# A change to a kernel

A Trainium2 kernel in Tile for eight cores. Each change is traced through the code before it is run; then its result is given, and at the end why.

## The reference

~~~python
import numpy as np
import jax
import jax.numpy as jnp
def _softmax(x, axis=-1):
    return jax.nn.softmax(x, axis=axis)
def _gelu(x):
    return jax.nn.gelu(x, approximate=True)
def _silu(x):
    return jax.nn.silu(x)
def _sigmoid(x):
    return jax.nn.sigmoid(x)
def _layernorm(x, axis=-1, eps=1e-5):
    m = jnp.mean(x, axis=axis, keepdims=True)
    v = jnp.var(x, axis=axis, keepdims=True)
    return (x - m) / jnp.sqrt(v + eps)
def _scatter_add(tgt, idx, src, axis=0):
    return tgt.at[idx].add(src)
def _segment_sum(src, seg, n):
    return jax.ops.segment_sum(src, seg, n)
kernel_name = 'mk_conv_preact_d2_conv_nchw32_5022cd'
def setup_float32(seed: int = 0):
    np.random.seed(seed)
    _w = jnp.asarray
    def _rec_inputs():
        import jax
        import jax.numpy as jnp
        _gk = jax.random.key(0)
        x = -0.000125 + 0.9999 * jax.random.normal(jax.random.fold_in(_gk, 1), (16, 32, 256, 256), jnp.float32)
        return x
    x = _rec_inputs()
    def _L0_conv_setup():
        import jax, jax.numpy as jnp
        import numpy as np
        MODES_H, MODES_W = (32, 32)
        IN_CH, OUT_CH = (32, 32)
        def dht2d(x, is_inverse=False):
            X = jnp.fft.fft2(x)
            h = X.real - X.imag
            if is_inverse:
                h = h / (x.shape[-2] * x.shape[-1])
            return h
        def flip_periodic(x):
            for ax in (-2, -1):
                x = jnp.roll(jnp.flip(x, axis=ax), 1, axis=ax)
            return x
        key = jax.random.key(0)
        k1, k2, k3 = jax.random.split(key, 3)
        init_std = (2.0 / (IN_CH + OUT_CH)) ** 0.5
        x = jax.random.normal(k1, (16, IN_CH, 256, 256), dtype=jnp.float32)
        weight = init_std * jax.random.normal(k2, (IN_CH, OUT_CH, 2 * MODES_H, 2 * MODES_W), dtype=jnp.float32)
        bias = init_std * jax.random.normal(k3, (OUT_CH, 1, 1), dtype=jnp.float32)
        return {'x': x, 'weight': weight, 'bias': bias}
    _L0_conv_all = _L0_conv_setup()
    _L0_conv_in = {k: v for k, v in _L0_conv_all.items() if k in ('weight', 'bias', )}
    del _L0_conv_all
    def _L1_conv_setup():
        import jax, jax.numpy as jnp
        import numpy as np
        from jax import lax
        EPS = 1e-05
        def _binarize_act(x):
            c = jnp.clip(x, -1.0, 1.0)
            return c + lax.stop_gradient(jnp.sign(x) - c)
        def _binarize_weight(w):
            wb = jnp.sign(jnp.sign(w) + 0.01)
            return w + lax.stop_gradient(wb - w)
        key = jax.random.key(0)
        k1, k2, k3, k4 = jax.random.split(key, 4)
        N, Cin, Cout, H, W = (16, 32, 32, 256, 256)
        return {'x': jax.random.normal(k1, (N, Cin, H, W), dtype=jnp.float32), 'weight': jax.random.normal(k2, (Cout, Cin, 3, 3), dtype=jnp.float32), 'gamma': jnp.ones((Cout,), dtype=jnp.float32), 'beta': jnp.zeros((Cout,), dtype=jnp.float32), 'running_mean': jax.random.normal(k3, (Cout,), dtype=jnp.float32) * 0.1, 'running_var': jax.random.uniform(k4, (Cout,), dtype=jnp.float32) + 0.5}
    _L1_conv_all = _L1_conv_setup()
    _L1_conv_in = {k: v for k, v in _L1_conv_all.items() if k in ('weight', 'gamma', 'beta', 'running_mean', 'running_var', )}
    del _L1_conv_all
    return {
        "x": x,
        "L0_conv_weight": _L0_conv_in["weight"],
        "L0_conv_bias": _L0_conv_in["bias"],
        "L1_conv_weight": _L1_conv_in["weight"],
        "L1_conv_gamma": _L1_conv_in["gamma"],
        "L1_conv_beta": _L1_conv_in["beta"],
        "L1_conv_running_mean": _L1_conv_in["running_mean"],
        "L1_conv_running_var": _L1_conv_in["running_var"],
    }
def reference_float32(x, L0_conv_weight, L0_conv_bias, L1_conv_weight, L1_conv_gamma, L1_conv_beta, L1_conv_running_mean, L1_conv_running_var):
    import jax
    import jax.numpy as jnp
    def _L0_conv_ref(x, weight, bias):
        import jax, jax.numpy as jnp
        import numpy as np
        MODES_H, MODES_W = (32, 32)
        IN_CH, OUT_CH = (32, 32)
        def dht2d(x, is_inverse=False):
            X = jnp.fft.fft2(x)
            h = X.real - X.imag
            if is_inverse:
                h = h / (x.shape[-2] * x.shape[-1])
            return h
        def flip_periodic(x):
            for ax in (-2, -1):
                x = jnp.roll(jnp.flip(x, axis=ax), 1, axis=ax)
            return x
        b, c, h, w = x.shape
        X = dht2d(x)
        Xr = flip_periodic(X)
        ch, cw = (h // 2, w // 2)
        sl_h = slice(ch - MODES_H, ch + MODES_H)
        sl_w = slice(cw - MODES_W, cw + MODES_W)
        Xc = X[:, :, sl_h, sl_w]
        Xrc = Xr[:, :, sl_h, sl_w]
        kernel = weight
        kernel_rev = flip_periodic(weight)
        x_even = (Xc + Xrc) * 0.5
        x_odd = (Xc - Xrc) * 0.5
        total = jnp.einsum('bixy,ioxy->boxy', x_even, kernel) + jnp.einsum('bixy,ioxy->boxy', x_odd, kernel_rev)
        pw_l = (w - 2 * MODES_W) // 2
        pw_r = pw_l + int(w % 2 == 1)
        ph_l = (h - 2 * MODES_H) // 2
        ph_r = ph_l + int(h % 2 == 1)
        total = jnp.pad(total, ((0, 0), (0, 0), (ph_l, ph_r), (pw_l, pw_r)))
        out = dht2d(total, is_inverse=True)
        out = out + bias
        return out
    def _L1_conv_ref(x, weight, gamma, beta, running_mean, running_var):
        import jax, jax.numpy as jnp
        import numpy as np
        from jax import lax
        EPS = 1e-05
        def _binarize_act(x):
            c = jnp.clip(x, -1.0, 1.0)
            return c + lax.stop_gradient(jnp.sign(x) - c)
        def _binarize_weight(w):
            wb = jnp.sign(jnp.sign(w) + 0.01)
            return w + lax.stop_gradient(wb - w)
        xb = _binarize_act(x)
        wb = _binarize_weight(weight)
        out = lax.conv_general_dilated(xb, wb, window_strides=(1, 1), padding=((1, 1), (1, 1)), dimension_numbers=('NCHW', 'OIHW', 'NCHW'))
        inv = gamma / jnp.sqrt(running_var + EPS)
        out = out * inv[None, :, None, None] + (beta - running_mean * inv)[None, :, None, None]
        return jax.nn.relu(out)
    def _gn(v, G=16, eps=1e-5):
        B_, C_, H_, W_ = v.shape
        g = v.reshape(B_, G, C_ // G, H_, W_)
        m = jnp.mean(g, axis=(2, 3, 4), keepdims=True)
        s = jnp.var(g, axis=(2, 3, 4), keepdims=True)
        return ((g - m) / jnp.sqrt(s + eps)).reshape(v.shape)
    def _ln_c(v, eps=1e-6):
        m = jnp.mean(v, axis=1, keepdims=True)
        s = jnp.var(v, axis=1, keepdims=True)
        return (v - m) / jnp.sqrt(s + eps)
    def _ln_t(v, eps=1e-5):
        m = jnp.mean(v, axis=-1, keepdims=True)
        s = jnp.var(v, axis=-1, keepdims=True)
        return (v - m) / jnp.sqrt(s + eps)
    def _to_tokens(v):
        B_, C_, H_, W_ = v.shape
        return v.reshape(B_, C_, H_ * W_).transpose(0, 2, 1)
    def _from_tokens(t, like):
        B_, C_, H_, W_ = like.shape
        return t.transpose(0, 2, 1).reshape(B_, C_, H_, W_)
    x = x + _L0_conv_ref(_gn(x), L0_conv_weight, L0_conv_bias)
    x = x + _L1_conv_ref(_gn(x), L1_conv_weight, L1_conv_gamma, L1_conv_beta, L1_conv_running_mean, L1_conv_running_var)
    return x
_drawn_inputs = setup_float32
def setup_float32(seed=0):
    import zlib
    import numpy as np
    out = dict(_drawn_inputs(seed))
    spreads = {'L1_conv_gamma': (1.0, 0.2), 'L1_conv_beta': (0.0, 0.8)}
    factors = {'L1_conv_running_mean': 8.0}
    for name, (base, spread) in spreads.items():
        noise = np.random.default_rng([zlib.crc32(name.encode()), seed]).standard_normal(out[name].shape)
        drawn = base * np.exp(spread * noise) if base else spread * noise
        out[name] = jnp.asarray(drawn.astype(out[name].dtype))
    for name, factor in factors.items():
        out[name] = (out[name] * factor).astype(out[name].dtype)
    return out
def setup_inputs():
    return {k: jnp.asarray(v).astype(jnp.bfloat16) for k, v in setup_float32(0).items()}
def reference(**inputs):
    out = reference_float32(**{k: v.astype(jnp.float32) for k, v in inputs.items()})
    return jax.tree.map(lambda v: v.astype(jnp.bfloat16), out)
~~~

## The kernel

This version passes the check below.

~~~python
import numpy as np
import concourse.bass as bass
from concourse import mybir
from concourse.libnrt import (
    PhysicalAddress,
    get_dma_mask_from_physical,
    logical_to_physical_core_id,
)
F16 = mybir.dt.float16
BF = mybir.dt.bfloat16
F32 = mybir.dt.float32
ACT = mybir.ActivationFunctionType
ALU = mybir.AluOpType
AX = mybir.AxisListType
G8 = [list(range(8))]
RING = 10
CREDIT = 2
def input_shard_spec():
    return {}
def _tables():
    n = 256
    ang = 2.0 * np.pi / n
    def cos(k):
        k = np.asarray(k) % n
        q = np.round(np.cos(ang * k) * 2.0**40) / 2.0**40
        return q
    def sin(k):
        return cos(np.asarray(k) - 64)
    f = 96 + np.arange(64)
    h = np.arange(128)
    a = np.zeros((128, 2, 128))
    at = 8 * (np.arange(64) // 8) + 2 * (np.arange(64) % 4) + np.arange(64) // 4 % 2
    for t in range(2):
        a[:, t, :64] = cos(np.outer(h + 128 * t, f[at]))
        a[:, t, 64:] = sin(np.outer(h + 128 * t, f[at]))
    a[:, :, 96] = 1.0
    b = np.zeros((128, 2, 2, 128))
    for t in range(2):
        c, s = cos(np.outer(h + 128 * t, f)), sin(np.outer(h + 128 * t, f))
        b[:, 0, t, :64], b[:, 0, t, 64:] = c, s
        b[:, 1, t, :64], b[:, 1, t, 64:] = -s, c
    b /= 16.0
    p = np.arange(64)
    fu = 96 + 8 * ((p % 32) // 4) + 4 * (p // 32) + p % 4
    row = (np.arange(256) - 9) % 256
    d = np.stack([cos(np.outer(fu, row)), sin(np.outer(fu, row))], axis=1) / 16.0
    w = np.arange(256)
    c, s = cos(np.outer(f, w)), sin(np.outer(f, w))
    e = np.concatenate([c + s, c - s], axis=0) / 16.0
    return (x.astype(np.float16) for x in (a, b, d, e))
def kernel(tc, ins, outs):
    nc = tc.nc
    x, wt_in = ins["x"], ins["L0_conv_weight"]
    out = outs[0]
    ta, tb, td, te = _tables()
    ch = np.arange(128) % 32
    gmask = (ch[:, None] // 2 == np.arange(16)[None, :]).astype(np.float32)
    pairm = 0.5 * (np.arange(32)[:, None] // 2 == ch[None, :] // 2).astype(np.float32)
    ta_d = nc.inline_tensor(ta, name="tab_a")
    tb_d = nc.inline_tensor(tb, name="tab_b")
    td_d = nc.inline_tensor(td, name="tab_d")
    te_d = nc.inline_tensor(te, name="tab_e")
    id_d = nc.inline_tensor(np.eye(128, dtype=np.float32), name="tab_id")
    gm_d = nc.inline_tensor(gmask, name="tab_gm")
    rep_d = nc.inline_tensor((np.arange(32)[:, None] == ch[None, :]).astype(np.float16), name="tab_rep")
    pm_d = nc.inline_tensor(pairm, name="tab_pm")
    with (
        tc.sbuf_pool(name="const", bufs=1) as cp,
        tc.sbuf_pool(name="work", bufs=1) as wp,
        tc.psum_pool(name="ps", bufs=1) as pp,
    ):
        A = cp.tile([128, 2, 128], F16, name="A")
        B = cp.tile([128, 2, 2, 128], F16, name="B")
        D = cp.tile([64, 2, 256], F16, name="D")
        E = cp.tile([128, 256], F16, name="E")
        idf = cp.tile([128, 128], F32, name="idf")
        idb = cp.tile([128, 128], BF, name="idb")
        gm = cp.tile([128, 16], F32, name="gm")
        pm = cp.tile([32, 128], F32, name="pm")
        ones = cp.tile([128, 128], F32, name="ones")
        rep = cp.tile([32, 128], F16, name="rep")
        tiny = cp.tile([128, 1], F32, name="tiny")
        nc.scalar.dma_start(out=A[:], in_=ta_d[:])
        nc.scalar.dma_start(out=idf[:], in_=id_d[:])
        nc.vector.memset(ones[:], 1.0)
        nc.scalar.activation(tiny[:], ones[:, 0:1], ACT.Sqrt)
        pair = cp.tile([128, 2, 4, 1024], BF, name="pair")
        land = [
            [cp.tile([128, 4, 1024], BF, name=f"land{d}{h}")[:] if h == 0 or d < 2 else pair[:, d - 2] for h in range(2)]
            for d in range(4)
        ]
        W = cp.tile([128, 32, 256], BF, name="W")
        XM = cp.tile([128, 2, 8, 2, 128], F16, name="XM")
        XR = cp.tile([128, 6144 + 2], BF, name="XR")
        SA = cp.tile([128, RING, 258], BF, name="SA")
        SB = cp.tile([128, RING, 258], BF, name="SB")
        for eo in range(2):
            nc.gpsimd.memset(XM[64 * eo : 64 * eo + 32, 1], 0.0)
            nc.gpsimd.memset(XM[64 * eo + 32 : 64 * eo + 64, 0], 0.0)
        for S in (SA, SB):
            nc.gpsimd.memset(S[:, :, 0:1], 0.0)
            nc.gpsimd.memset(S[:, :, 257:258], 0.0)
        gate = [None]
        def set_gate():
            gate[0] = nc.cur_bb.bb.instructions[-1].name
        def hold(inst):
            tc.add_manual_dep(
                inst.ins, gate[0],
                mybir.DependencyInfo(mybir.DependencyClass.Sync, mybir.DependencyReason.DATA),
                reason="loads behind the exchange",
            )
        xh_tiles = {}
        pid_s = nc.sync.partition_id()
        pid_p = nc.gpsimd.partition_id()
        xb = [x[bass.ds(pid_s + 8 * b, 1)] for b in range(2)]
        xp = [x[bass.ds(pid_p + 8 * b, 1)] for b in range(2)]
        prm = cp.tile([32, 5 + 288], BF, name="prm")
        def load_xh(b, k, held=False):
            t = wp.tile([128, 8, 256], BF, name="xh", tag="x4", bufs=7)
            ld = nc.sync.dma_start(
                out=t[:],
                in_=xb[b][:, 4 * k : 4 * k + 4].rearrange("o c (t p) w -> p (o c t) w", p=128),
            )
            if held:
                hold(ld)
            xh_tiles[b, k] = t
        raw = pair[:].rearrange("p d a (o m) -> p (d a o) m", m=256)
        def load_w():
            def src(r, n):
                return wt_in[:, :, bass.ds(r, n), :].rearrange("i o u v -> i o (u v)")
            nc.sync.dma_start(out=raw[96:128], in_=src(57 - pid_s * 8, 4))
            nc.sync.dma_start(out=raw[64:96, :, 0:192], in_=src(61 - pid_s * 8, 3))
            nc.sync.dma_start(out=raw[64:96, :, 192:256], in_=src((64 - pid_s * 8) % 64, 1))
            for par in range(2):
                nc.sync.dma_start(out=W[32 * par : 32 * par + 32], in_=src(pid_s * 8 + 4 * par, 4))
        def flip_w():
            rv = raw[64:128].rearrange("p o (u v) -> p o u v", v=64)
            wv = W[64:128].rearrange("p o (u v) -> p o u v", v=64)
            nc.vector.tensor_copy(wv[:, :, :, 0], rv[:, :, ::-1, 0])
            for uu in range(4):
                nc.vector.tensor_copy(wv[:, :, uu, 1:64], rv[:, :, 3 - uu, 63:0:-1])
        def load_rows(t, b, g0, n, held=False, eng=None):
            xr = (xp if eng else xb)[b].rearrange("o c (g r) w -> r (o c) g w", r=4)
            eng = eng or nc.sync
            for q in range(1, 4):
                ld = eng.dma_start(out=t[32 * q : 32 * q + 32], in_=xr[q - 1][:, g0 : g0 + n])
                if held and q == 1:
                    hold(ld)
            if g0 == 0:
                eng.dma_start(out=t[0:32, 1:n], in_=xr[3][:, 0 : n - 1])
                eng.dma_start(out=t[0:32, 0:1], in_=xr[3][:, 63:64])
            else:
                eng.dma_start(out=t[0:32], in_=xr[3][:, g0 - 1 : g0 + n - 1])
        xa = {}
        staged = nc.dram_tensor("staged", (16, 128, 2048), BF, kind="Internal")
        def stage_rows(c):
            with tc.If(pid_p == 1):
                xr = x[8 * (c // 8)].rearrange("c (g r) w -> r c g w", r=4)
                g0 = 8 * (c % 8)
                for q in range(4):
                    dst = staged[c, 32 * q : 32 * q + 32].rearrange("p (g w) -> p g w", w=256)
                    if q:
                        nc.gpsimd.dma_start(out=dst, in_=xr[q - 1][:, g0 : g0 + 8])
                    elif g0:
                        nc.gpsimd.dma_start(out=dst, in_=xr[3][:, g0 - 1 : g0 + 7])
                    else:
                        nc.gpsimd.dma_start(out=dst[:, 1:8], in_=xr[3][:, 0:7])
                        nc.gpsimd.dma_start(out=dst[:, 0:1], in_=xr[3][:, 63:64])
        def edge_tile(b, us):
            xa[b, us] = wp.tile([128, 2, 256], BF, name="xw", tag="xw", bufs=3)
            return xa[b, us]
        def load_above(b, held=False):
            load_rows(edge_tile(b, -1), b, 62, 2, held)
        def keep_first(b):
            nc.vector.tensor_copy(edge_tile(b, 32)[:], xa[b, 0][:, 0:2])
        def load_xa(b, c, eng=None):
            s = 2048 * ((8 * b + c) % 3)
            xa[b, c] = XR[:, s : s + 2048].rearrange("p (g w) -> p g w", w=256)
            load_rows(xa[b, c], b, 8 * c, 8, eng=eng)
        def relayed_xa(b, c):
            with tc.If(pid_p > 0):
                load_xa(b, c, nc.gpsimd)
            return xa[b, c].rearrange("p g w -> p (g w)")
        names = ["L0_conv_bias", "L1_conv_gamma", "L1_conv_beta", "L1_conv_running_mean", "L1_conv_running_var"]
        def load_params():
            nc.scalar.dma_start(out=gm[:], in_=gm_d[:])
            nc.scalar.dma_start(out=B[:], in_=tb_d[:])
            with nc.allow_non_contiguous_dma(reason="small parameter loads"):
                for j, nm in enumerate(names):
                    ap = ins[nm][:]
                    ap = ap.rearrange("c a b -> c (a b)") if len(ap.shape) == 3 else ap.unsqueeze(1)
                    nc.gpsimd.dma_start(out=prm[:, j : j + 1], in_=ap)
                nc.gpsimd.dma_start(
                    out=prm[:, 5:].rearrange("i (o k) -> i o k", k=9),
                    in_=ins["L1_conv_weight"].rearrange("o i a b -> i o (a b)"),
                )
            nc.gpsimd.dma_start(out=pm[:], in_=pm_d[:])
            nc.gpsimd.dma_start(out=rep[:], in_=rep_d[:])
            nc.gpsimd.dma_start(out=D[:], in_=td_d[:])
            nc.gpsimd.dma_start(out=E[:], in_=te_d[:])
        vf = cp.tile([128, 5], F32, name="vf")
        sh = cp.tile([128, 6], F32, name="sh")
        bias, gam, bet, mu, var_ = (vf[:, j : j + 1] for j in range(5))
        t0, inv, svec, nS, bs, bd = (sh[:, j : j + 1] for j in range(6))
        ws = cp.tile([128, 9, 32], F16, name="ws")
        LW = cp.tile([128, 6, 3, 32], F16, name="LW")
        def prep_params():
            v = nc.vector
            nc.gpsimd.memset(LW[:], 0.0)
            sg = wp.tile([128, 9, 32], F16, name="sg", tag="junk", bufs=1)
            v.tensor_copy(idb[:], idf[:])
            pps = pp.tile([128, 293], F32, name="pps", tag="g", bufs=1)
            nc.tensor.matmul(pps[:], rep[:], prm[:], start=True, stop=True)
            v.tensor_copy(vf[:], pps[:, 0:5])
            v.tensor_scalar(
                sg[:], pps[:, 5:].rearrange("p (o k) -> p k o", k=9), 0.0, 2.0, ALU.is_ge, ALU.mult
            )
            v.tensor_scalar(t0, var_, 1e-5, None, ALU.add)
            nc.scalar.activation(t0, t0, ACT.Sqrt)
            v.reciprocal(t0, t0)
            v.tensor_tensor(inv, t0, gam, ALU.mult)
            v.tensor_tensor(t0, mu, inv, ALU.mult)
            v.tensor_tensor(svec, bet, t0, ALU.subtract)
            v.tensor_scalar(nS, svec, -1.0, 0.0, ALU.mult, ALU.add)
            v.tensor_tensor(bs, bias, svec, ALU.add)
            dg = cp.tile([32, 32], F32, name="dg")
            v.tensor_scalar(dg[:], idf[0:32, 0:32], sh[0:32, 1:2], None, ALU.mult)
            return sg, dg
        def finish_params(sg, dg):
            v = nc.vector
            ips = pp.tile([128, 33], F32, name="ips", tag="g", bufs=1)
            nc.tensor.matmul(ips[:, 0:32], ones[0:32, :], dg[:], start=True, stop=True)
            nc.tensor.matmul(ips[:, 32:33], pm[:], vf[0:32, 0:1], start=True, stop=True)
            v.tensor_tensor(bd, bias, ips[:, 32:33], ALU.subtract)
            v.scalar_tensor_tensor(
                ws[:], sg[:], -1.0, ips[:, 0:32].unsqueeze(1).to_broadcast([128, 9, 32]), ALU.add, ALU.mult
            )
        def prep_weights():
            taps = [
                {3: 0, 0: 1, 1: 2},
                {0: 0, 1: 1, 2: 2},
                {1: 0, 2: 1, 3: 2},
                {2: 0, 3: 1, 0: 2},
                {1: 1, 2: 2},
                {3: 0, 0: 1},
            ]
            for v, m in enumerate(taps):
                for q, kh in m.items():
                    nc.gpsimd.tensor_copy(
                        LW[32 * q : 32 * q + 32, v], ws[32 * q : 32 * q + 32, 3 * kh : 3 * kh + 3]
                    )
        Tt, Pt, sts = {}, {}, {}
        SQ = {0: ["ad", "dd", "ad", "pd", "ad", "pd", "ad", "dp"], 1: ["pp"] + ["pd"] * 7}
        def stage1(b, k):
            if k == 0:
                Tt[b] = wp.tile([128, 2, 128, 32], F16, name="T", tag="T", bufs=1)
                Pt[b] = wp.tile([128, 2, 16], F32, name="P", tag="P", bufs=2)
            T, P = Tt[b], Pt[b]
            xt = xh_tiles[b, k]
            tp, gr = [], {}
            for e, sq in enumerate(SQ[b][k]):
                g = 2 * k + e
                if sq == "d":
                    junk = wp.tile([128, 1024], BF, name="junk", tag="x1s", bufs=3)
                    xs = xt[:, 4 * e : 4 * e + 4, :].rearrange("p a w -> p (a w)")
                    nc.vector.scalar_tensor_tensor(
                        junk[:], xs, 1.0, xs, ALU.mult, ALU.mult, accum_out=P[:, 1, g : g + 1]
                    )
            for e, sq in enumerate(SQ[b][k]):
                g = 2 * k + e
                tps = pp.tile([128, 2, 2, 128], F32, name="tps", tag="a", bufs=3)
                blks = [
                    (im, w, t, xt[:, 2 * (2 * e + im) + t, 128 * w : 128 * w + 128])
                    for im in range(2) for w in range(2) for t in range(2)
                ]
                for im, w, t, blk in blks:
                    nc.tensor.matmul(tps[:, im, w, :], blk, A[:, t, :], start=t == 0, stop=t == 1)
                if sq == "p":
                    gram = pp.tile([128, 128], F32, name="gram", tag="g", bufs=1)
                    for n, (_, _, _, blk) in enumerate(blks):
                        nc.tensor.matmul(gram[:], blk, blk, start=n == 0, stop=n == 7)
                nc.scalar.activation(
                    T[:, :, :, 2 * g : 2 * g + 2].rearrange("p w u i -> p i w u"),
                    tps[:], ACT.Copy, scale=1.0 / 16.0,
                )
                if sq == "a":
                    junk = wp.tile([128, 1024], BF, name="junk", tag="x1s", bufs=3)
                    xs = xt[:, 4 * e : 4 * e + 4, :].rearrange("p a w -> p (a w)")
                    nc.scalar.activation(junk[:], xs, ACT.Square, accum_out=P[:, 1, g : g + 1])
                if sq == "p":
                    junk = wp.tile([128, 128], F32, name="junk", tag="junk", bufs=1)
                    nc.vector.scalar_tensor_tensor(
                        junk[:], gram[:], 1.0, idf[:], ALU.mult, ALU.mult, accum_out=P[:, 1, g : g + 1]
                    )
                nc.vector.tensor_reduce(P[:, 0, g : g + 1], tps[:, :, :, 96], AX.XY, ALU.add)
        def stats(b):
            P = Pt[b]
            junk = wp.tile([128, 128], F32, name="junk", tag="junk", bufs=1)
            jf = junk[:, 0:16]
            sps = pp.tile([128, 2, 16], F32, name="sps", tag="g", bufs=1)
            nc.tensor.matmul(
                sps[:].rearrange("p a g -> p (a g)"), ones[:], P[:].rearrange("p a g -> p (a g)"),
                start=True, stop=True,
            )
            st = wp.tile([128, 6], F32, name="st", tag="st", bufs=2)
            for s in range(2):
                nc.vector.scalar_tensor_tensor(
                    jf, sps[:, s, :], 1.0 / 131072.0, gm[:], ALU.mult, ALU.mult, accum_out=st[:, s : s + 1]
                )
            nc.vector.tensor_tensor(st[:, 2:3], st[:, 0:1], st[:, 0:1], ALU.mult)
            nc.vector.tensor_tensor(st[:, 3:4], st[:, 1:2], st[:, 2:3], ALU.subtract)
            nc.vector.tensor_scalar(st[:, 3:4], st[:, 3:4], 0.0, 1e-5, ALU.max, ALU.add)
            nc.scalar.activation(st[:, 4:5], st[:, 3:4], ACT.Sqrt)
            nc.vector.reciprocal(st[:, 4:5], st[:, 4:5])
            sts[b] = st
        def sign_bias(b):
            st = sts[b]
            nc.vector.tensor_tensor(st[:, 5:6], bd, st[:, 0:1], ALU.subtract)
        def stage2(b):
            T = Tt[b]
            Fq = wp.tile([128, 2, 8, 2, 64], F16, name="Fq", tag="FM", bufs=1)
            def part(t, mid=None):
                last = t == 3
                fps = pp.tile([128, 2, 2, 128], F32, name="fps", tag="g" if last else "a", bufs=1 if last else 3)
                for s2 in range(2):
                    if s2 and mid:
                        mid()
                    for j in range(2):
                        for n, (cs, w) in enumerate([(0, 0), (0, 1), (1, 0), (1, 1)]):
                            u0 = 64 * cs + 8 * (2 * t + s2) + 4 * j
                            nc.tensor.matmul(
                                fps[:, s2, j, :], T[:, w, u0 : u0 + 4, :].rearrange("p u i -> p (u i)"),
                                B[:, cs, w, :], start=n == 0, stop=n == 3,
                            )
                return fps
            def evac(t, fps):
                rstd = sts[b][:, 4:5]
                o = Fq[:, :, 2 * t : 2 * t + 2].rearrange("p e s j v -> p (s j) e v")
                i = fps[:].rearrange("p s j (e v) -> p (s j) e v", v=64)
                if t % 2:
                    nc.scalar.activation(o, i, ACT.Identity, scale=rstd)
                else:
                    nc.vector.tensor_scalar(o, i, rstd, None, ALU.mult)
            fps0 = part(0, lambda: stats(b))
            nc.vector.memset(T[:, :, 96, :], 0.0)
            fps1 = part(1)
            evac(0, fps0)
            fps2 = part(2)
            fps3 = part(3)
            evac(1, fps1)
            evac(2, fps2)
            evac(3, fps3)
            return Fq
        def a2a_in(cc, sem, Fq):
            n = 0
            for par in range(2):
                for eo in range(2):
                    p0 = 64 * eo + 32 * par
                    n += cc.remote_dma_broadcast_einops(
                        XM[p0 : p0 + 32, par],
                        Fq[64 * par : 64 * par + 64, eo].rearrange("p s j v -> p s (j v)"),
                        remote_sem=sem, rearrange="R (c i) S m -> S i R c m", sizes={"c": 2},
                    )
            return n
        mps = {}
        def mix_banks(b):
            for k in range(4):
                mps[k] = pp.tile([128, 16, 32], F32, name="mps", tag="xc"[k // 2], bufs=2)
                nc.vector.memset(mps[k][:], 0.0)
        def mix(b):
            M = wp.tile([128, 4, 16, 32], F16, name="M", tag="FM", bufs=1)
            XMv = XM[:].rearrange("p a r c m -> p (a r) c m")
            for k in range(4):
                for v4 in range(16):
                    for vq in range(4):
                        v = 16 * vq + v4
                        nc.tensor.matmul(
                            mps[k][32 * vq : 32 * vq + 16, v4, :],
                            XMv[:, :, k // 2, 64 * (k % 2) + v], W[:, :, 64 * k + v],
                            start=True, stop=True, tile_position=(0, 32 * vq),
                        )
                if k % 2:
                    nc.scalar.activation(M[:, k], mps[k][:], ACT.Copy)
                else:
                    nc.vector.tensor_copy(M[:, k], mps[k][:])
            return M
        def a2a_out(cc, sem, M, Tin):
            n = 0
            for vq in range(4):
                n += cc.remote_dma_broadcast_einops(
                    Tin[:, vq, :],
                    M[32 * vq : 32 * vq + 16].rearrange("p k v o -> p k (v o)"),
                    remote_sem=sem, rearrange="R (p S) k m -> S (p R k) m", sizes={"p": 2, "k": 4},
                )
            return n
        Tvs, Gs = {}, {}
        def keep_warm(t, n):
            wps = pp.tile([128, 512], F32, name="wps", tag="g", bufs=1)
            for _ in range(n):
                nc.tensor.matmul(wps[:], idb[:], t[:, 0:2, :].rearrange("p a w -> p (a w)"), start=True, stop=True)
        def untangle(b, Tin):
            Tv = wp.tile([64, 32, 64], F16, name="Tv", tag="FM", bufs=1)
            for vq in range(4):
                o = Tv[:, :, 16 * vq : 16 * vq + 16].rearrange("p o v -> p v o")
                i = Tin[:, vq].rearrange("p (v o) -> p v o", o=32)
                if vq % 2:
                    nc.scalar.activation(o, i, ACT.Copy)
                else:
                    nc.vector.tensor_copy(o, i)
            Tvs[b] = Tv
            Gs[b] = wp.tile([128, 256, 32], F16, name="G", tag="T" if b else "G", bufs=1)
        def inverse1(b, h0, n):
            Tv, G = Tvs[b], Gs[b]
            hs = slice(h0, h0 + n)
            for o8 in range(4):
                gps = pp.tile([128, 8, 64], F32, name="gps", tag="a", bufs=3)
                for oi in range(8):
                    for cs in range(2):
                        nc.tensor.matmul(
                            gps[64 * cs : 64 * cs + 64, oi, 0:n], Tv[:, 8 * o8 + oi, :], D[:, cs, hs],
                            start=True, stop=True, tile_position=(0, 64 * cs),
                        )
                dst = G[:, hs, 8 * o8 : 8 * o8 + 8].rearrange("p h c -> p c h")
                if o8 % 2:
                    nc.scalar.activation(dst, gps[:, :, 0:n], ACT.Copy)
                else:
                    nc.vector.tensor_copy(dst, gps[:, :, 0:n])
        x1s_t = {}
        late = []
        def sign_unit(b, us):
            st, G = sts[b], Gs[b]
            pos = 2 * (us + 1) % RING
            ur = us % 32
            if us < 0:
                xt = xa[b, -1][:]
            elif us == 32:
                xt = xa[b, 32][:]
            else:
                xt = xa[b, us // 4][:, 2 * (us % 4) : 2 * (us % 4) + 2, :]
            first = b == 0 and us < 2
            xps = pp.tile([128, 2, 256], F32, name="xps", tag="a" if first else "x", bufs=3 if first else 2)
            nc.tensor.matmul(xps[:], idb[:], xt, start=True, stop=False, skip_group_check=True)
            for s in range(2):
                g = (2 * ur + s + 2) % 64
                nc.tensor.matmul(
                    xps[:, s, :], G[:, 4 * g : 4 * g + 4, :].rearrange("p h c -> p (h c)"), E[:],
                    start=False, stop=True, skip_group_check=True,
                )
            nc.scalar.activation(SA[:, pos : pos + 2, 1:257], xps[:], ACT.Sign, bias=st[:, 5:6])
            if 0 <= us < 32:
                late.append((us, xps))
                while late and not first:
                    v, ps = late.pop(0)
                    x1s = wp.tile([128, 2, 256], F32, name="x1s", tag="x1s", bufs=3)
                    nc.scalar.activation(x1s[:], ps[:], ACT.Identity, bias=bs)
                    x1s_t[b, v] = x1s
            nc.vector.tensor_copy(SB[64:128, pos : pos + 2, 1:257], SA[64:128, pos : pos + 2, 1:257])
            if pos == 0:
                nc.vector.tensor_copy(SB[0:64, RING - 1, 1:257], SA[0:64, 0, 1:257])
                nc.vector.tensor_copy(SB[0:64, 0, 1:257], SA[0:64, 1, 1:257])
            else:
                nc.vector.tensor_copy(SB[0:64, pos - 1 : pos + 1, 1:257], SA[0:64, pos : pos + 2, 1:257])
        def conv_unit(b, u, ost, so):
            pos = 2 * (u + 1) % RING
            prv = (pos - 1) % RING
            cps = pp.tile([128, 2, 256], F32, name="cps", tag="c", bufs=2)
            def mm(qo, var, kw, rhs, dst, start, stop):
                nc.tensor.matmul(
                    dst, LW[:, var, kw, :], rhs, start=start, stop=stop, tile_position=(0, 32 * qo),
                )
            jobs = []
            for qo in range(4):
                o = cps[32 * qo : 32 * qo + 32]
                if qo in (1, 2):
                    parts = [(qo, SA, pos, 2, o)]
                    if qo == 1 and u == 0:
                        parts = [(4, SA, pos, 1, o[:, 0:1]), (1, SA, pos + 1, 1, o[:, 1:2])]
                elif qo == 3:
                    parts = [(3, SB, pos, 2, o)]
                else:
                    if u == 0:
                        parts = [(5, SB, prv, 1, o[:, 0:1]), (0, SB, pos, 1, o[:, 1:2])]
                    elif pos == 0:
                        parts = [(0, SB, prv, 1, o[:, 0:1]), (0, SB, pos, 1, o[:, 1:2])]
                    else:
                        parts = [(0, SB, prv, 2, o)]
                seq = []
                for var, S, p0, n, dst in parts:
                    for kw in range(3):
                        seq.append((qo, var, kw, S[:, p0 : p0 + n, kw : kw + 256], dst, kw == 0, kw == 2))
                jobs.append(seq)
            for i in range(max(map(len, jobs))):
                for seq in jobs:
                    if i < len(seq):
                        mm(*seq[i])
            nc.vector.scalar_tensor_tensor(
                ost[:, so : so + 2, :], cps[:], nS, x1s_t.pop((b, u))[:], ALU.max, ALU.add
            )
        def store(src, r0, n, b, g0, q):
            orow = out[8 * b + r0 : 8 * b + r0 + n].rearrange("b c (g r) w -> r (b c) g w", r=4)
            src = src.rearrange("p (g w) -> p g w", w=256)
            g1 = g0 + src.shape[1]
            if q:
                nc.sync.dma_start(out=orow[q - 1][:, g0:g1], in_=src)
            elif g0 == 0:
                nc.sync.dma_start(out=orow[3][:, 0 : g1 - 1], in_=src[:, 1:])
                nc.sync.dma_start(out=orow[3][:, 63:64], in_=src[:, 0:1])
            else:
                nc.sync.dma_start(out=orow[3][:, g0 - 1 : g1 - 1], in_=src)
        ARRIVE = [(1, 2, 3), (4, 5, 6, 7)]
        def arms():
            for arm in tc.SwitchCoreId([mybir.EngineType.Pool], n=128):
                rank = arm.logical % 8
                base = arm.logical - rank
                ids = [logical_to_physical_core_id(base + r, arm.node_id_4) for r in range(8)]
                phys = [PhysicalAddress.from_phys(i, node_id=arm.node_id_4) for i in ids]
                if rank:
                    masks = {rank: get_dma_mask_from_physical(ids[rank], ids[0])}
                else:
                    masks = [get_dma_mask_from_physical(i, ids[0]) for i in ids]
                yield rank, phys, masks
        def ship(cc, k, b, g0, ost, rows=None, c=0):
            flat = ost[:, g0 % 8 : g0 % 8 + 4].rearrange("p g w -> p (g w)")
            d = k % 4
            arrived, credit = cc.sems[3 * d : 3 * d + 2], cc.sems[3 * d + 2]
            extra = [] if rows is None else [rows]
            relay = cc.sems[11 + c] if extra else None
            def own(src, g):
                for q in range(4):
                    store(src[32 * q : 32 * q + 32], 0, 1, b, g, q)
            if k == 0:
                with tc.If(pid_s < 1):
                    own(flat, g0)
            for rank, phys, masks in arms():
                if rank == 0:
                    if k >= 4 or extra:
                        cc.remote_sem_update_broadcast(credit, release=land[d] + extra)
                        cc.wait_inc(credit, CREDIT, acquire_for_writing=[tiny[:]])
                        for r in extra:
                            cc.wait_inc(relay, bin(masks[1]).count("1"), acquire=[r])
                    else:
                        cc.wait_entry_barrier(synchronizes=land[d])
                elif k >= 4 or extra:
                    cc.wait_inc(credit, CREDIT, block_collective=True)
                for h, grp in enumerate(ARRIVE):
                    L = land[d][h]
                    if rank == 0:
                        cc.wait_inc(arrived[h], 4 * sum(bin(masks[r]).count("1") for r in grp), acquire=[L])
                    elif rank in grp:
                        p0 = 32 * (rank % 4)
                        for q in range(4):
                            cc.remote_dma(
                                L[p0 : p0 + 32, q, :], flat[32 * q : 32 * q + 32],
                                remote_sem=arrived[h], pid=phys[0].pnc, routing_id=phys[0].rid,
                                dma_engine_mask=masks[rank],
                            )
                if rank == 1:
                    for r in extra:
                        cc.remote_dma(
                            r, staged[c], remote_sem=relay, pid=phys[0].pnc, routing_id=phys[0].rid,
                            dma_engine_mask=masks[rank],
                        )
            with tc.If(pid_s < 1):
                if k == 1:
                    own(flat, g0)
                elif k % 2:
                    own(ost[:].rearrange("p g w -> p (g w)"), g0 - 4)
                for h, grp in enumerate(ARRIVE):
                    p0 = 32 * (grp[0] % 4)
                    for q in range(4):
                        store(land[d][h][p0 : p0 + 32 * len(grp), q, :], grp[0], len(grp), b, g0, q)
        def send_in(cc, sem, b):
            n = a2a_in(cc, sem, stage2(b))
            set_gate()
            cc.wait_inc(sem, n, acquire=[XM[:]])
        def send_out(cc, sem, b):
            n = a2a_out(cc, sem, mix(b), Tins[b])
            set_gate()
            cc.wait_inc(sem, n, acquire=[Tins[b]])
        Tin2 = cp.tile([128, 4, 512], F16, name="Tin2")
        Tins = [Tin2[64 * b : 64 * b + 64] for b in range(2)]
        later = {}
        def at(b, u, *fns):
            later.setdefault((b, u), []).extend(fns)
        for part in range(1, 4):
            at(0, 6 * part - 2, lambda part=part: inverse1(0, 64 * part, 64))
        for k in range(1, 8):
            at(0, (5, 7, 9, 11, 13, 15, 17)[k - 1], lambda k=k: stage1(1, k))
        for c in range(3, 16):
            g = 4 * c - 13
            at(max(g, 2) // 32, max(g, 2) % 32, lambda c=c: stage_rows(c))
        at(0, 18, lambda: send_in(cc, cc.sems[12], 1), lambda: sign_bias(1))
        at(0, 21, lambda: mix_banks(1), lambda: send_out(cc, cc.sems[13], 1))
        at(0, 24, lambda: untangle(1, Tins[1]), lambda: inverse1(1, 0, 64))
        for part in range(1, 4):
            at(1, 6 * part - 3, lambda part=part: inverse1(1, 64 * part, 64))
        for b in range(2):
            at(b, 2, lambda b=b: keep_first(b))
        with tc.manual_schedule():
            with tc.collective(replica_groups=G8, shared_outs=[XM[:]], sems=1) as cc:
                load_params()
                for k in range(8):
                    load_xh(0, k)
                load_w()
                load_xh(1, 0)
                mix_banks(0)
                for k in range(8):
                    stage1(0, k)
                send_in(cc, cc.sems[0], 0)
            load_xh(1, 1, True)
            load_above(0)
            load_xh(1, 2)
            load_xa(0, 0)
            flip_w()
            parts = prep_params()
            with tc.collective(replica_groups=G8, shared_outs=[Tins[0]], sems=1) as cc:
                send_out(cc, cc.sems[0], 0)
            load_xh(1, 3, True)
            load_xa(0, 1)
            load_xh(1, 4)
            load_xa(0, 2)
            for k in range(5, 8):
                load_xh(1, k)
            load_above(1)
            shared = [XM[:], Tins[1], XR[:, 6144:]] + [L for both in land for L in both]
            finish_params(*parts)
            sign_bias(0)
            prep_weights()
            stage1(1, 0)
            keep_warm(xh_tiles[1, 1], 3)
            untangle(0, Tins[0])
            inverse1(0, 0, 32)
            with tc.collective(replica_groups=G8, shared_outs=shared, sems=27) as cc:
                for b in range(2):
                    for us in range(-1, 2):
                        sign_unit(b, us)
                    for u in range(32):
                        if u % 4 == 0:
                            ost = wp.tile([128, 8, 256], BF, name="ost", tag="ost", bufs=3)
                        if b == 0 and u == 0:
                            sign_unit(b, 2)
                        elif b == 0 and u == 2:
                            inverse1(0, 32, 32)
                            sign_unit(b, 3)
                            sign_unit(b, 4)
                        elif u <= 30 and (b or u > 2):
                            sign_unit(b, u + 2)
                        conv_unit(b, u, ost, 2 * (u % 4))
                        if u % 2:
                            k = 16 * b + u // 2
                            c = k // 2 + 2
                            if k % 2 == 0 and 3 <= c < 16:
                                ship(cc, k, b, 2 * u - 2, ost, relayed_xa(c // 8, c % 8), c)
                            else:
                                ship(cc, k, b, 2 * u - 2, ost)
                        for fn in later.get((b, u), ()):
                            fn()
~~~

## The check

Each version is built for the chip and then run in the instruction-level simulator with its race detector on. The run must end, and the outputs must be finite and agree with the reference within bounds. A version can fail by a data race, a semaphore race, a deadlock, NaN or inf, wrong values, a read of memory that it has not written, or a refusal by the build. The simulator fills memory that was never written with NaN and refuses most reads of bytes that still belong to an earlier tile. Tile gives a tile its slot at its first write; tiles of one tag take their slots in the order in which the code first writes them, while other ready work may be reordered; a deadlock over slots is found when the kernel is built.

## Change 1, to the kernel above

~~~diff
--- before.py
+++ after.py
@@ -567,8 +567,9 @@
                     own(ost[:].rearrange("p g w -> p (g w)"), g0 - 4)
                 for h, grp in enumerate(ARRIVE):
                     p0 = 32 * (grp[0] % 4)
-                    for q in range(4):
-                        store(land[d][h][p0 : p0 + 32 * len(grp), q, :], grp[0], len(grp), b, g0, q)
+                    n = len(grp)
+                    oo = out[8 * b + grp[0] : 8 * b + grp[0] + n].rearrange("b c h w -> (b c) (h w)")
+                    nc.sync.dma_start(out=oo[:, g0 * 1024 : g0 * 1024 + 4096], in_=land[d][h][p0 : p0 + 32 * n].rearrange("p q f -> p (q f)"))
         def send_in(cc, sem, b):
             n = a2a_in(cc, sem, stage2(b))
             set_gate()
~~~

### Trace

1. The diff has one hunk, at the tail of `ship`, inside the last `with tc.If(pid_s < 1):`. The four `store(land[d][h][p0 : p0 + 32 * len(grp), q, :], ...)` calls per `h` are removed. In their place come `n = len(grp)`, a DRAM view `oo` of shape (32n, 65536), and one `nc.sync.dma_start` of 4096 elements per partition from `land[d][h]`. No semaphore, pool tag or PSUM bank is named. `own`, the remote DMAs and the credit waits are unchanged.

2. Shapes and bounds. For h=0, grp=(1,2,3), so p0=32, n=3 and the source is `land[d][0][32:128]`: 96 partitions of (4,1024), flattened to 4096. For h=1, grp=(4,5,6,7), so p0=0, n=4 and the source has 128 partitions. The destination for b=0, h=0 is `out[1:4]`, viewed as 96 rows of 65536. The call passes `2 * u - 2`: u=1 gives g0=0, u=15 gives 28, u=31 gives 60. The column start g0*1024 is then 0, 28672 and 61440, and the last slice ends at 65536. Both sides match and stay inside. The source steps partitions only in dim 0 and the dtype is BF on both sides, so a plain copy on the sync queue is legal.

3. Which bytes are in `land`? On the sender, `flat = ost[:, g0 % 8 : g0 % 8 + 4].rearrange("p g w -> p (g w)")`, so each partition has 1024 elements: four groups g of 256. The send is `L[p0 : p0 + 32, q, :], flat[32 * q : 32 * q + 32]`. A partition of `land` is therefore one sample and channel, with element q*1024 + g*256 + w. The order is q outer, g inner.

4. Which image row is (q, g)? `load_rows` puts `xr[q - 1][:, g0 : g0 + n]` at partitions 32q for q=1..3, with `"o c (g r) w -> r (o c) g w", r=4`; this is row 4(g0+g)+q-1. For q=0 it takes `xr[3]` at g0-1, which is row 4(g0+g)-1, the same formula, wrapping to row 255 at g=0 of g0=0. The old `store` inverted exactly this: `orow[q - 1][:, g0:g1]` for q>0 and `orow[3][:, g0 - 1 : g1 - 1]` for q=0. `own` still does so.

5. Where does the new copy put (q, g)? Its flat destination is g0*1024 + q*1024 + g*256 + w. With 256 elements per row, that is row 4*g0 + 4q + g. First trip, g0=0: (q=1,g=0) holds row 0 and lands on row 4; (1,1) holds row 4 and lands on row 5; (0,0) holds row 255 and lands on row 0; (3,3) holds row 14 and lands on row 15. Middle trip, g0=28: (2,1) holds row 117 and lands on row 121. Last trip, g0=60: (3,3) holds row 254 and lands on row 255.

6. Could some rows agree by chance? Agreement needs 4g + q - 1 = 4q + g, that is 3(g - q) = 1, which has no integer solution; the wrapped row 255 lands on row 0 and does not agree either. Every row of every shipped sample is misplaced.

7. Does anything later rearrange `out`? In the printed code `out` is only written, by `store` and this copy. Samples 8b come from `own` and stay right; ranks 1 to 7 supply 14 of 16 samples.

8. Does an earlier failure class appear? The data reads follow `cc.wait_inc(arrived[h], ..., acquire=[L])`, which still covers all four q sends of the group through its factor 4. The buffer goes back through `cc.remote_sem_update_broadcast(credit, release=land[d] + extra)` four ships later, still naming the tiles the new DMA reads. The 16 slices per sample tile 65536 columns once each and `own` writes other samples, so no two writes to `out` overlap and no element is left unwritten.

9. Could a hang come from the DMA? Each partition has one contiguous 8 KiB run, far below the Trainium skill's limit of 65,535 descriptors per engine on this queue. Removing stores removes no explicit wait.

10. Weighing: legality, ordering and coverage hold, while the row map is certain to be wrong on every schedule. The output contains the residual x, drawn with spread near 1, so swapped rows differ by order 1. The forecast is finite but wrong values in 14 of 16 samples.

Verdict before the run: it gives wrong values (chance of passing: 2 in 100).

### Result

The version gave wrong values.

~~~text
AssertionError: relative error 1.086947e+00 > 2e-2
assert 1.0869468460516651 < 0.02
~~~

## Trying a fix

Steps 4 to 6 found this: the single `nc.sync.dma_start` keeps the q-outer order of `land`, so shipped rows are misplaced, hence relative error 1.086947e+00 > 2e-2. To keep the merged copy, the repair is to land data in row order, start one row earlier and wrap row 255.

~~~diff
--- before.py
+++ after.py
@@ -551,5 +551,6 @@
                         for q in range(4):
                             cc.remote_dma(
-                                L[p0 : p0 + 32, q, :], flat[32 * q : 32 * q + 32],
+                                L[p0 : p0 + 32, :, 256 * q : 256 * q + 256],
+                                flat[32 * q : 32 * q + 32].rearrange("p (g w) -> p g w", w=256),
                                 remote_sem=arrived[h], pid=phys[0].pnc, routing_id=phys[0].rid,
                                 dma_engine_mask=masks[rank],
@@ -570,5 +571,10 @@
                     n = len(grp)
                     oo = out[8 * b + grp[0] : 8 * b + grp[0] + n].rearrange("b c h w -> (b c) (h w)")
-                    nc.sync.dma_start(out=oo[:, g0 * 1024 : g0 * 1024 + 4096], in_=land[d][h][p0 : p0 + 32 * n].rearrange("p q f -> p (q f)"))
+                    got = land[d][h][p0 : p0 + 32 * n].rearrange("p g f -> p (g f)")
+                    if g0:
+                        nc.sync.dma_start(out=oo[:, g0 * 1024 - 256 : g0 * 1024 + 3840], in_=got)
+                    else:
+                        nc.sync.dma_start(out=oo[:, 0:3840], in_=got[:, 256:4096])
+                        nc.sync.dma_start(out=oo[:, 65280:65536], in_=got[:, 0:256])
         def send_in(cc, sem, b):
             n = a2a_in(cc, sem, stage2(b))
~~~

Element g*1024 + q*256 + w now goes to row 4*(g0+g)+q-1, so one contiguous copy per group is right; the first trip splits off row 255. The slices tile all 65536 columns once. Four sends per sender still match the factor 4 in the arrival count. The new risk is `remote_dma` with three-dimensional operands, and four sends whose 512-byte runs interleave without overlapping. Acceptance of that form is likely. Chance of passing: 84 in 100.

The patched version was refused by the build.

~~~text
AssertionError: expected contiguous dims after the partition dim: ap=[[4096, 32], [1024, 4], [1, 256]]
~~~

### A second try, on top of the first

The first try's row map was not refuted: the build stopped before any value was compared, because the patch fell short in how it sends. The message's ap=[[4096, 32], [1024, 4], [1, 256]] is `L[p0 : p0 + 32, :, 256 * q : 256 * q + 256]`: 32 partitions of a 4096-element row, then four runs of 256 elements with a step of 1024. `cc.remote_dma` wants one contiguous run after the partition dim. The layout needs each run at g*1024 + q*256, so the send must be cut by g as well as q. Each send then carries 256 contiguous elements on both sides. A sender in a group now makes 16 sends per trip, so the arrival count needs the factor 16 in place of 4. The merged store and its wrap stay.

~~~diff
--- before.py
+++ after.py
@@ -546,11 +546,11 @@
                     L = land[d][h]
                     if rank == 0:
-                        cc.wait_inc(arrived[h], 4 * sum(bin(masks[r]).count("1") for r in grp), acquire=[L])
+                        cc.wait_inc(arrived[h], 16 * sum(bin(masks[r]).count("1") for r in grp), acquire=[L])
                     elif rank in grp:
                         p0 = 32 * (rank % 4)
-                        for q in range(4):
+                        for q, g in [(q, g) for q in range(4) for g in range(4)]:
                             cc.remote_dma(
-                                L[p0 : p0 + 32, :, 256 * q : 256 * q + 256],
-                                flat[32 * q : 32 * q + 32].rearrange("p (g w) -> p g w", w=256),
+                                L[p0 : p0 + 32, g, 256 * q : 256 * q + 256],
+                                flat[32 * q : 32 * q + 32, 256 * g : 256 * g + 256],
                                 remote_sem=arrived[h], pid=phys[0].pnc, routing_id=phys[0].rid,
                                 dma_engine_mask=masks[rank],
~~~

Both operands of each send are now 32 partitions by 256 contiguous elements, the two-dimensional form the kernel already used. The sixteen runs per sample tile the 4096 landed elements once, and the wait counts all sixteen. The remaining risks are the fourfold number of sends repeated over the core arms, a larger semaphore total, and a limit on queued descriptors. None is shown to be exceeded, so passing is more likely than not. Chance of passing: 72 in 100.

The patched version passed the check.

The pass confirms the row map and the arrival count of 16 sends together; no run tested either alone, and the patched version was not run on a chip. The patch cures the fault and keeps the merged store, in two pieces where `g0` is 0. It gives up the long sends: each sender now makes sixteen of 256 elements per partition instead of four of 1024. No other printed place needs mending.

## Why change 1 failed

The rule comes from the code: `load_rows` interleaves the image rows over `q` and `g`, and whatever writes `out` has to undo that. Before the change `store` did so, with `(g r)`, `orow[q - 1]` and `orow[3]`, so the q-outer order inside a landed partition did no harm.

A chip would write the same misplaced rows, since the code's address arithmetic settles it. That rows differing by about the spread of x give this size of error is likely; the message names no element.

The trace in hindsight. The forecast was right, for the real cause. Step 5 decided it, by setting the destination row beside the source row of step 4; step 6 ruled out any accidental match.

Steps 8 and 9 raised no second fault, and the run reached the comparison with finite values, which agrees with both. The patched version keeps a merged store and passes, so the merging itself was not at fault, only the order of the data that it copied and the missing start one row earlier with the wrap of row 255. No step rested on left-out lines.

To carry over. When several strided stores are merged into one contiguous copy, write the image row of each source block and of its destination as formulas in the same indices and compare them, since matching shapes and full coverage do not show matching order.
